# A change to a kernel

A Trainium2 kernel in raw Bass. Each change is traced through the code before it is run; then its result is given, and at the end why.

## The inputs

From the reference program:

~~~python
kernel_name = 'mk_adaln_d2_jaxref_r8_abd6d9'
~~~

The reference program's inputs, by name, type and shape:

~~~text
L0_attn_x: float32 [1, 1024, 256]
L0_attn_Wq: float32 [2048, 256]
L0_attn_Wk: float32 [512, 256]
L0_attn_Wv: float32 [512, 256]
L0_attn_Wo: float32 [256, 2048]
L0_attn_q_scale: float32 [128]
L0_attn_k_scale: float32 [128]
L0_ffn_w_gate: float32 [256, 64]
L0_ffn_w_shared_up: float32 [256, 128]
L0_ffn_w_shared_down: float32 [64, 256]
L0_ffn_w_up: float32 [64, 256, 64]
L0_ffn_w_down: float32 [64, 32, 256]
L0_c: float32 [1, 256]
L0_wmod: float32 [256, 1536]
L1_attn_log_A_diag: float32 [128]
L1_attn_B_mat: float32 [128, 256]
L1_attn_C_mat: float32 [256, 128]
L1_attn_D_vec: float32 [256]
L1_attn_ln_w: float32 [256]
L1_attn_ln_b: float32 [256]
L1_ffn_gate_weight: float32 [8, 256]
L1_ffn_gate_up_proj: float32 [8, 1024, 256]
L1_ffn_down_proj: float32 [8, 256, 512]
L1_c: float32 [1, 256]
L1_wmod: float32 [256, 1536]
~~~

## The kernel

This version passes the check below. Parts that the changes do not touch are left out, as marked.

~~~python
import concourse.bass as bass
from concourse import mybir
from contextlib import ExitStack
F32 = mybir.dt.float32
F32R = mybir.dt.float32r
BF16 = mybir.dt.bfloat16
I32 = mybir.dt.int32
U32 = mybir.dt.uint32
ALU = mybir.AluOpType
ACT = mybir.ActivationFunctionType
AX = mybir.AxisListType
P = 128
T, D = 1024, 256
NT = T // P
KC = D // P
NG, HPG, HD = 4, 4, 128
E0, H0, TOPK0, CAP = 64, 32, 6, 128
HS = 64
E1, H1, TOPK1 = 8, 512, 2
EPT0 = P // H0
IT0 = E0 // EPT0
NSTATE = 128
QKV = HPG * HD + 2 * HD
PAIRS = TOPK1 * NT
# ... lines 25 to 31 stand in the diff
ROUTE1 = (1, 3)
NBL = (T // 2 * TOPK1 + LEFT_OVER + E1 * (SLOTS1 - 1)) // SLOTS1
NB1 = NBE + NBL
# ... lines 35 to 37 left out
MASKED = -1e30
# ... lines 39 to 55 left out
UNITS = 2 * (1 + IT0)
NW = 7
NC0 = 4
SUMS = (0, 6)
# ... lines 60 to 116 left out
        for k, u, j0, nb in prob_blocks_at(n):
# ... lines 118 to 154 left out
def program(nc, x_d, w_attn_d, w_out_d, qk_scale_d, gate0_d, ffn0_d, c_d, wmod_d, const_d,
            ssm_vec_d, bmat_d, cmat_d, lnwb_d, gate1_d, gate_up_d, down1_d, out_d, wt0_d, rows1_d, first_rows1_d, sums1_d):
    ctx = ExitStack()
    def sem(name):
        return ctx.enter_context(nc.semaphore(name))
    def keep(name, shape, dt=F32):
        return ctx.enter_context(nc.sbuf_tensor(name, shape, dt))
    with ctx:
# ... lines 163 to 186 left out
        def stage(*specs):
            with ExitStack() as s:
                return [s.enter_context(nc.sbuf_tensor(name, shape, dt)) for name, shape, dt in specs]
# ... lines 190 to 195 left out
        def weights(name, shape, dt=F32):
            return first_layer.enter_context(nc.sbuf_tensor(name, shape, dt))
        wqkv_hi = weights("wqkv_hi", [P, KC, QKV], F32R)
        (wqkv_raw,) = stage(("wqkv_raw", [P, KC, QKV], F32))
        (wqkv_lo,) = stage(("wqkv_lo", [P, KC, QKV], F32R))
        weights("under_wqkv", [P, KC, QKV])
        q_f = weights("q_f", [P, 2, HPG * HD])
        k_f = weights("k_f", [P, 4, HD])
        sq = weights("sq", [P, HPG * HD])
        sqk = weights("sqk", [P, HD])
        (const,) = stage(("const", [P, 4 * P + 1], F32))
        qT_hi, qT_lo = [], []
        for c in range(2):
            qT_hi.append(weights(f"qT_hi{c}", [P, HPG, 512], F32R))
            qT_lo.append(weights(f"qT_lo{c}", [P, HPG, 512], F32R))
        kT_hi = weights("kT_hi", [P, 3, 512], F32R)
        kT_lo = weights("kT_lo", [P, 3, 512], F32R)
        wo_hi = weights("wo_hi", [P, HPG, D], F32R)
        (wo_raw,) = stage(("wo_raw", [P, HPG, D], F32))
        (wo_lo,) = stage(("wo_lo", [P, HPG, D], F32R))
        weights("under_wo", [P, HPG, D])
        (v_hi, v_lo, prob, pT_hi, pT_lo, oT_hi, oT_lo, r_sb, o_f, mx, negb, rsum, rinv, rqs, gabs) = stage(
            ("v_hi", [P, 16, HD], F32R), ("v_lo", [P, 16, HD], F32R),
            ("prob", [P, 3, T], F32),
            ("pT_hi", [P, NUNITS, 4, 512], F32R), ("pT_lo", [P, NUNITS, 4, 512], F32R),
            ("oT_hi", [P, HPG, 512], F32R), ("oT_lo", [P, HPG, 512], F32R),
            ("r_sb", [P, 2, 512], F32), ("o_f", [P, 512], F32),
            ("mx", [P, 2], F32), ("negb", [P, 2], F32), ("rsum", [P, 2, 4], F32), ("rinv", [P, 2, 4], F32),
            ("rqs", [P, NT, HPG], F32), ("gabs", [P, 2, D], F32))
        _, wmod, _, hT_a, _, xn_a, wmod1_t = stage(
# ... lines 226 to 229 left out
        HT = NT // 2
        xn_h = keep("xn_h", [P, HT, D])
# ... lines 232 to 236 left out
        ws = keep("ws", [P, HT, E0])
        wc = keep("wc", [P, HT, E0])
        sel_b = keep("sel_b", [P, NT, E0], BF16)
        top = keep("top", [P, NT, 8])
        topi = keep("topi", [P, NT, 8], U32)
        topf = keep("topf", [P, NT, 8])
# ... lines 243 to 258 stand in the diff
            ("ends", [P, 4, E1], F32), ("count_i", [P, 2, E1], I32), ("pos_i", [P, 2, PAIRS], I32),
            ("in_block", [P, PAIRS], F32), ("block_at", [P, PAIRS], F32), ("block_end", [P, NBL, E1], F32),
            ("owner", [P, NBL], F32), ("code", [P, NBL], F32), ("token_f", [P, NBL], I32), ("empty", [P, NBL], F32),
# ... lines 262 to 268 stand in the diff
        xn_r = keep("xn_r", [P, NT, D])
        wdn = keep("wdn", [P, E1, H1 // P, D])
        wgate1 = keep("wgate1", [P, KC, E1])
# ... lines 272 to 277 stand in the diff
        a_t = keep("a_t", [P, 1])
# ... lines 279 to 284 stand in the diff
        key1, sig1, place1, out1 = eights(key), eights(sig), eights(ws), eights(eq)
        ps = ctx.enter_context(nc.psum_tensor("ps", [P, 8, 512], F32))
        (setup_loaded, x_loaded, consts_ready, c_tanh, c_ready, mod_done, mod_ready, vec_step, ln_normed,
# ... lines 288 to 291 left out
         wo_scaled, y_added, kv_projected, key_sums, keys_copied, q_sums, r_spread, r_copied, o_normed) = [sem(n) for n in (
# ... lines 293 to 298 left out
        (gate_loaded, logits_done, logits_exp, shifted, sel_ready, counted, wc_ready,
         wc_transposed, wT_ready, wT_stored, w_ready, up_done, silu_done, gated, weighted,
         hid_hi_done, hid_lo_done, down_done, ssm_loaded, a_step, u_done, scanned, hc_done, z_ready,
         z_transposed, stored) = [sem(n) for n in (
            "gate_loaded logits_done logits_exp shifted sel_ready counted wc_ready "
            "wc_transposed wT_ready wT_stored w_ready up_done silu_done gated weighted "
            "hid_hi_done hid_lo_done down_done ssm_loaded a_step u_done scanned hc_done z_ready "
            "z_transposed stored").split()]
        w_raw_in = [sem(f"w_raw_in{b}") for b in range(NW)]
        wbc_in = [sem(f"wbc_in{b}") for b in range(NC0)]
# ... lines 309 to 314 stand in the diff
         xgT_ready, gate_done, value_done, fa1_done, hid1_done, hid_transposed, hidT_ready, expert_done,
         y_ready) = [sem(n) for n in (
            "w1_loaded rows_stored chosen_ready counted1 map_ready mapped slots_ready owners_ready xg_transposed "
            "xgT_ready gate_done value_done fa1_done hid1_done hid_transposed hidT_ready expert_done "
            "y_ready").split()]
        w_scaled = sem("w_scaled")
        one_ready = sem("one_ready")
        first_mod_loaded = sem("first_mod_loaded")
        rest_mod_loaded = sem("rest_mod_loaded")
        mod1_loaded = sem("mod1_loaded")
        mod_copied = sem("mod_copied")
        banks_marked = sem("banks_marked")
        x_in_sum = sem("x_in_sum")
        gate_up_done = sem("gate_up_done")
        places_ready = sem("places_ready")
        first_rows_stored = sem("first_rows_stored")
        c_loaded = sem("c_loaded")
        scales_loaded = sem("scales_loaded")
        x_rest_loaded = sem("x_rest_loaded")
        gates0_ready = sem("gates0_ready")
        cols_done = sem("cols_done")
        cols_copied = sem("cols_copied")
        sums_read = sem("sums_read")
        shift_ready = sem("shift_ready")
        rows_normed = sem("rows_normed")
        key_copied = sem("key_copied")
        x_kept = sem("x_kept")
        gates1_ready = sem("gates1_ready")
        x_shifted = sem("x_shifted")
# ... lines 344 to 349 left out
        def _(sp):
            sp.dma_start(ccol[:], c_d).then_inc(c_loaded, 16)
            sp.dma_start(wmod[:, :, 0:2 * D], wmod_d[:, 0, :, 0:2 * D]).then_inc(first_mod_loaded, 16)
            sp.dma_start(const[:], const_d).then_inc(setup_loaded, 16)
            sp.dma_start(wqkv_raw[:], w_attn_d[0]).then_inc(wqkv_raw_in, 16)
            sp.dma_start(qks[:], qk_scale_d).then_inc(scales_loaded, 16)
            sp.dma_start(wmod[:, :, 2 * D:], wmod_d[:, 0, :, 2 * D:]).then_inc(rest_mod_loaded, 16)
            sp.dma_start(wo_raw[:], w_out_d[0]).then_inc(wo_raw_in, 16)
            sp.dma_start(wmod1_t[:], wmod_d[:, 1, :, :]).then_inc(mod1_loaded, 16)
            for g in range(NG):
                if g < NG - 1:
                    sp.wait_ge(projected, g * NT + NT)
                    sp.dma_start(wqkv_raw[:], w_attn_d[g + 1]).then_inc(wqkv_raw_in, 16)
                if g > 0:
                    sp.wait_ge(wo_done, g * 4)
                    sp.dma_start(wo_raw[:], w_out_d[g]).then_inc(wo_raw_in, 16)
            def load_weights(u):
# ... lines 367 to 374 stand in the diff
                h, i = divmod(u, 1 + IT0)
                k = combine_loads[0]
                combine_loads[0] += 1
                if k >= NC0:
                    sp.wait_ge(weighted, weighted_by(k - NC0))
                sp.wait_ge(wT_stored, 16 * h + 16)
                sp.dma_start(wbc[:, k % NC0, :], rows0[i - 1][:, 512 * h:512 * h + 512].unsqueeze(1).to_broadcast(
                    [EPT0, H0, 512])).then_inc(wbc_in[k % NC0], 16)
            sp.wait_ge(scored, STEPS - PHASE)
            sp.wait_ge(square_sums, PHASES * 4)
            sp.wait_ge(key_sums, PHASES * 4)
            sp.dma_start(wgate[:], gate0_d).then_inc(gate_loaded, 16)
            for u in range(3):
                load_weights(u)
            sp.wait_ge(scored, STEPS)
            for u in range(3, 4):
                load_weights(u)
            sp.wait_ge(y_added, 4 * NG)
# ... lines 393 to 396 left out
            sp.dma_start(svec[:], ssm_vec_d).then_inc(ssm_loaded, 16)
            sp.dma_start(bT[:], bmat_d).then_inc(ssm_loaded, 16)
            sp.dma_start(cT[:], cmat_d).then_inc(ssm_loaded, 16)
            sp.dma_start(lnwb[:], lnwb_d.unsqueeze(0).to_broadcast([P, 2, D])).then_inc(ssm_loaded, 16)
            sp.dma_start(wgate1[:], gate1_d).then_inc(ssm_loaded, 16)
            for u in range(4, UNITS):
                if u + 3 >= NW and u + 3 < UNITS:
                    load_weights(u + 3)
                if u % (1 + IT0):
                    load_combine(u)
# ... lines 407 to 423 stand in the diff
                sp.dma_start(sums1_rows[:, 4 * h:4 * h + 4, :], x[:, 4 * h:4 * h + 4, :]).then_inc(x_in_sums, 16)
            sp.dma_start(sums1_d[T:T + SLOTS1, :], x[:, 0, :]).then_inc(x_in_sums, 16)
            for b in range(NYO):
                sp.wait_ge(yo_out[b], 16 * len(range(b, NB1, NYO)))
            sp.dma_start(out_d.rearrange("(p t) d -> p (t d)", p=P),
                         sums1_d[0:T, :].rearrange("(p t) d -> p (t d)", p=P)).then_inc(stored, 16)
            sp.wait_ge(stored, 16)
        @block.gpsimd
        def _(pool):
# ... lines 433 to 457 left out
            def scale_down(u):
                b = u % NW
                pool.wait_ge(w_raw_in[b], 16 * (u // NW) + 16)
# ... lines 461 to 467 left out
            def shifted_rows(h):
                pool.wait_ge(gates1_ready, 2)
                pool.wait_ge(x_kept, 2 * h + 2)
                nc.gpsimd.tensor_tensor(x_b[:, 4 * h:4 * h + 4, :], x[:, 4 * h:4 * h + 4, :],
                                        lnwb[:, 1:2, :].to_broadcast([P, HT, D]), ALU.add).then_inc(x_shifted, 1)
# ... lines 473 to 529 left out
            for b in range(NXG):
                if b == 3:
                    pool.wait_ge(ln_normed, NT + 2)
# ... lines 533 to 544 left out
        def _(act):
# ... lines 546 to 557 left out
            nc.scalar.activation(iota[:], const[:, 3 * P:4 * P], ACT.Copy).then_inc(consts_ready, 1)
# ... lines 559 to 567 left out
            def modulate(k, layer, col, kc, bank):
                act.wait_ge(ln_transposed, 4 + 2 * k + kc + 1)
                nc.scalar.activation(hT_h[:, kc, :], ps[:, bank, :], ACT.Identity,
                                     bias=modc[:, layer, col + kc:col + kc + 1],
                                     scale=opc[:, layer, col + 2 + kc:col + 3 + kc]).then_inc(h_full, 1)
# ... lines 573 to 606 left out
            def keep_rows(h):
                act.wait_ge(sums_read, h + 1)
                for r in range(2):
                    nc.scalar.activation(x[:, 4 * h + 2 * r:4 * h + 2 * r + 2, :].rearrange("p r d -> p (r d)"),
                                         ps[:, SUMS[h] + r, :], ACT.Copy).then_inc(x_kept, 1)
            def weights_high(u):
                b = u % NW
                act.wait_ge(w_scaled, u + 1)
                nc.scalar.activation(w_sp[:, b, 0, :], w_raw[:, b, 1, :], ACT.Copy).then_inc(w_high, 1)
# ... lines 616 to 640 left out
            def keys_values(j, bank):
# ... lines 642 to 644 left out
                nc.scalar.activation(v_hi[:, j % 16, :], ps[:, bank, HD:2 * HD], ACT.Copy).then_inc(v_split, 1)
                act.wait_ge(key_sums, j + 1)
            def queries(j, bank):
# ... lines 648 to 650 left out
                nc.scalar.activation(sq[:], ps[:, bank, :], ACT.Square).then_inc(squares, 1)
# ... lines 652 to 671 left out
            for n in range(FIRST, LAST):
# ... lines 673 to 705 left out
                if m is not None:
                    act.wait_ge(o_normed, m + 1)
                    if m >= HPG and m % HPG == 0:
                        act.wait_ge(wo_done, 2 * (m // HPG))
                    nc.scalar.activation(oT_hi[:, m % HPG, :], o_f[:], ACT.Copy).then_inc(oT_hi_done, 1)
            def gate_half(u):
# ... lines 712 to 714 left out
                nc.scalar.activation(fa[:, u % 2, :], ps[:, UPS[u % 2], :], ACT.Silu).then_inc(silu_done, 1)
            def gated_high(u):
                act.wait_ge(weighted, u + 1)
                if u >= 2:
                    act.wait_ge(down_done, u - 1)
                nc.scalar.activation(hid_hi[:, u % 2, :], fc[:, u % 2, :], ACT.Copy).then_inc(hid_hi_done, 1)
# ... lines 721 to 724 left out
            for u in range(UNITS):
# ... lines 726 to 744 left out
                if u == 16:
                    combine_out(1, SUMS[1])
                if u == 18:
# ... lines 748 to 776 stand in the diff
                    act.wait_ge(value_done, b - 1)
                for kc in range(KC):
# ... lines 779 to 781 left out
            def hidden_in(b):
                act.wait_ge(hid_transposed, b + 1)
                if b >= 2:
# ... lines 785 to 791 stand in the diff
                    if b >= 2:
                        act.wait_ge(hid1_done, b - 1)
                    nc.scalar.activation(fa1[:, b % 2, :], ps[:, GATE1, :], ACT.Silu).then_inc(fa1_done, 1)
                if b > 0:
# ... lines 796 to 805 stand in the diff
                    chances(1)
        @block.vector
        def _(dve):
# ... lines 809 to 850 left out
            def normalise(src, dst, tiles):
                for t in tiles:
                    nc.vector.tensor_scalar(dst[:, t % dst.shape[1], :], src(t), mv[:, t, 0:1], rs_y[:, LNC + t:LNC + t + 1],
                                            ALU.subtract, ALU.mult).then_inc(ln_normed, 1)
# ... lines 855 to 940 left out
            def keys_values(j, bank):
# ... lines 942 to 944 left out
                nc.vector.tensor_copy(k_f[:, j % 4, :], ps[:, bank, 0:HD]).then_inc(keys_copied, 1)
# ... lines 946 to 1080 left out
            def gate(u):
# ... lines 1082 to 1087 left out
                if i == 0:
                    nc.vector.tensor_tensor(fc[:, u % 2, :], fa[:, u % 2, :], value, ALU.mult).then_inc(weighted, 1)
                else:
                    k = IT0 * h + i - 1
                    nc.vector.tensor_tensor(value, fa[:, u % 2, :], value, ALU.mult).then_inc(gated, 1)
                    dve.wait_ge(gated, k + 1)
                    dve.wait_ge(wbc_in[k % NC0], 16 * (k // NC0) + 16)
# ... lines 1095 to 1107 left out
            def layer_out_stats(h):
                dve.wait_ge(down_done, (1 + IT0) * (h + 1))
# ... lines 1110 to 1118 left out
            def state_rows(h):
                for mc in range(KC):
                    dve.wait_ge(hc_done, 2 * h + mc + 1)
                    nc.vector.scalar_tensor_tensor(zT[:, mc, :], hT_h[:, mc, :], opd[:, mc:mc + 1],
                                                   ps[:, SUMS[h] + 1 - mc, :], ALU.mult, ALU.add).then_inc(z_ready, 1)
            def state_stats(h):
                link(stats(sums_of(h), tiles_of(h), lambda t: dve.wait_ge(z_transposed, 2 * h + (t % 4) // 2 + 1)))
# ... lines 1126 to 1137 left out
            def route_shift(h, bank):
                s = slice(4 * h, 4 * h + 4)
                shape = [P, HT, E1]
                dve.wait_ge(logits_done, 3 + h)
                lg = ps[:, bank, 0:HT * E1].rearrange("p (t e) -> p t e", t=HT)
                link(nc.vector.reduce_max(rsm[:, 0, s], lg, AX.X))
                nc.vector.tensor_tensor(sig1[:, s, :], lg, rsm[:, 0, s].unsqueeze(2).to_broadcast(shape),
                                        ALU.subtract).then_inc(shifted, 1)
            def route(h):
# ... lines 1147 to 1160 left out
                experts = iota[:, 0:E1].unsqueeze(1).to_broadcast(shape)
                for k in range(TOPK1):
                    ins = nc.vector.tensor_tensor(chosen[:, s, k, :], experts, topf[:, s, k:k + 1].to_broadcast(shape),
                                                  ALU.is_equal)
# ... lines 1165 to 1170 stand in the diff
                                             rsm[:, 2, s].unsqueeze(1).to_broadcast([P, TOPK1, HT]), ALU.mult))
            def earlier(i, tiles):
                return ps[:, ROUTE1[i], tiles[0] * E1:(tiles[-1] + 1) * E1].rearrange("p (t e) -> p t e", e=E1)
            def block_starts(sizes):
                link(nc.vector.tensor_tensor_scan(ends[:, 1, :], one[:].to_broadcast([P, E1]), sizes, 0.0, ALU.mult,
                                                  ALU.add))
                link(nc.vector.tensor_tensor(ends[:, 2, :], ends[:, 1, :], sizes, ALU.subtract))
            def early_blocks():
# ... lines 1179 to 1216 left out
            def pair_places(nt):
                for k in range(TOPK1):
                    ins = nc.vector.tensor_tensor(placed[:, 0:nt, k, :], chosen[:, 0:nt, k, :], place1[:, 0:nt, :],
                                                  ALU.mult)
                link(ins)
                np_ = TOPK1 * nt
                link(nc.vector.reduce_sum(at_pair[:, 0:np_], placed[:, 0:nt, :, :].rearrange("p t k e -> p (t k) e"),
                                          AX.X))
                link(nc.vector.tensor_copy(pos_i[:, 0, 0:np_], at_pair[:, 0:np_]))
                link(nc.vector.tensor_scalar(pos_i[:, 1, 0:np_], pos_i[:, 0, 0:np_], SLOTS1 - 1, None,
                                             ALU.bitwise_and))
                link(nc.vector.tensor_copy(in_block[:, 0:np_], pos_i[:, 1, 0:np_]))
                link(nc.vector.tensor_tensor(block_at[:, 0:np_], at_pair[:, 0:np_], in_block[:, 0:np_], ALU.subtract))
            def pair_map(nt, nb):
                np_ = TOPK1 * nt
                link(nc.vector.tensor_tensor(block_eq[:, 0:np_, 0:nb],
                                             iota128[:, 0:nb].unsqueeze(1).to_broadcast([P, np_, nb]),
                                             block_at[:, 0:np_].unsqueeze(2).to_broadcast([P, np_, nb]), ALU.is_equal))
                nc.vector.tensor_scalar(block_hot[:, 0:np_, 0:nb], block_eq[:, 0:np_, 0:nb], row_id[:, 0:1], None,
                                        ALU.mult)
                for k in range(TOPK1):
                    pair_no = iota[:, 1 + k * NT:1 + k * NT + nt].unsqueeze(2).to_broadcast([P, nt, nb])
                    nc.vector.tensor_tensor(
                        block_hot[:, 0:np_, NBL:NBL + nb].rearrange("p (t k) n -> p t k n", k=TOPK1)[:, :, k, :],
                        block_eq[:, 0:np_, 0:nb].rearrange("p (t k) n -> p t k n", k=TOPK1)[:, :, k, :],
                        pair_no, ALU.mult)
                nc.vector.tensor_tensor(slot_hot[:, 0:np_, :], iota[:].unsqueeze(1).to_broadcast([P, np_, SLOTS1]),
                                        in_block[:, 0:np_].unsqueeze(2).to_broadcast([P, np_, SLOTS1]),
                                        ALU.is_equal).then_inc(map_ready, 1)
            def owners(nb, b0):
                link(nc.vector.tensor_tensor(block_end[:, 0:nb, :], ends[:, 1:2, :].to_broadcast([P, nb, E1]),
                                             iota128[:, 0:nb].unsqueeze(2).to_broadcast([P, nb, E1]), ALU.is_le))
                link(nc.vector.reduce_sum(owner[:, 0:nb], block_end[:, 0:nb, :], AX.X))
                nc.vector.tensor_scalar(owner_i[:, b0:b0 + nb], owner[:, 0:nb], float(E1 - 1), None,
                                        ALU.min).then_inc(owners_ready, 1)
            def slots(i, nb, b0):
                dve.wait_ge(mapped, i + 1)
                cd, hits = code[:, 0:nb], ps[:, ROUTE1[i], MAP_AT[i]:MAP_AT[i] + 2 * nb]
                link(nc.vector.tensor_copy(cd, hits[:, 0:nb]))
                link(nc.vector.scalar_tensor_tensor(cd, hits[:, nb:2 * nb], float(P), cd, ALU.mult, ALU.add))
                link(nc.vector.tensor_scalar(token_f[:, 0:nb], cd, float(T - P), None, ALU.add))
                nc.vector.tensor_scalar(token_i[:, b0:b0 + nb], token_f[:, 0:nb], (T // 2 if i == 0 else T) - 1, None,
                                        ALU.bitwise_and).then_inc(slots_ready, 1)
                dve.wait_ge(slots_ready, i + 1)
                link(nc.vector.tensor_scalar(empty[:, 0:nb], cd, 0.0, spare_row[:, i:i + 1], ALU.is_equal, ALU.mult))
                link(nc.vector.tensor_copy(cd, token_i[:, b0:b0 + nb]))
                nc.vector.tensor_tensor(pair_i[:, b0:b0 + nb], cd, empty[:, 0:nb], ALU.add).then_inc(places_ready, 1)
            def spread_weights(nt, nb):
# ... lines 1265 to 1276 left out
                ins.then_inc(weights_spread, 1)
            def slot_weights(i, nb, b0):
                dve.wait_ge(weights_mapped, i + 1)
# ... lines 1280 to 1283 left out
            for u in range(UNITS):
# ... lines 1285 to 1309 left out
                if u == 16:
                    dve.wait_ge(ssm_loaded, 80)
                    nc.vector.tensor_scalar(opd[:], svec[:, 1:1 + KC], 1.0, None, ALU.add)
                    nc.vector.tensor_tensor(lnwb[:], lnwb[:], gates[:, 2:3, :].to_broadcast([P, 2, D]),
# ... lines 1314 to 1349 stand in the diff
                    link(stats(xt, tiles_of(1)))
            def expert_hidden(b):
                dve.wait_ge(fa1_done, b + 1)
                dve.wait_ge(value_done, b + 1)
                if b >= 2:
                    dve.wait_ge(hid_transposed, b - 1)
                nc.vector.tensor_tensor(hid1[:, b % 2, :], fa1[:, b % 2, :], ps[:, VALUE1, :],
                                        ALU.mult).then_inc(hid1_done, 1)
            def expert_out(b):
                dve.wait_ge(expert_done, b + 1)
                if b >= NYO:
# ... lines 1361 to 1413 stand in the diff
        def _(pe):
            def three(out, w_hi_, w_lo_, m_hi, m_lo, start, stop):
                nc.tensor.matmul(out, w_hi_, m_hi, start=start, stop=False, skip_group_check=True)
                nc.tensor.matmul(out, w_hi_, m_lo, start=False, stop=False, skip_group_check=True)
                return nc.tensor.matmul(out, w_lo_, m_hi, start=False, stop=stop, skip_group_check=True)
            def transpose_input(hf):
                pe.wait_ge(ln_normed, 4 * hf + 4)
# ... lines 1421 to 1486 left out
            def scores(n):
# ... lines 1488 to 1502 left out
                nc.tensor.matmul(ps[:, pair + c, kw - P:kw], ident_b[:], mask_b[:], start=False, stop=True,
                                 skip_group_check=True).then_inc(scored, 1)
# ... lines 1505 to 1524 left out
            def output_rows(y, bank):
                g, p = y // 4, y // 2
                pe.wait_ge(wo_ready, g + 1)
                for h in range(HPG):
                    pe.wait_ge(oT_lo_done, HPG * p + h + 1)
# ... lines 1530 to 1534 left out
            def router(gate, width, bank, col):
# ... lines 1536 to 1540 left out
                ins.then_inc(logits_done, 1)
# ... lines 1542 to 1554 left out
            def mark_banks(h):
                for b in range(SUMS[h], SUMS[h] + 2):
                    for t in range(4):
                        ins = nc.tensor.matmul(ps[:, b, t * P:(t + 1) * P], ident_b[:], mask_b[:], start=(t == 0), stop=(t == 3),
                                               skip_group_check=True)
# ... lines 1560 to 1574 left out
            def down(u):
# ... lines 1576 to 1583 left out
                ins.then_inc(down_done, 1)
            pe.wait_ge(wqkv_ready, 1)
            for n in range(FIRST, LAST):
# ... lines 1587 to 1610 left out
                for kind, index, detail, place in BANK_AT[n]:
                    bank = ROTATING[place % 3]
                    if kind == "kv":
# ... lines 1614 to 1618 left out
                        project(ps[:, bank, 0:2 * HD], index % NT, slice(HPG * HD, QKV)).then_inc(kv_projected, 1)
                    elif kind == "q":
# ... lines 1621 to 1623 left out
                        project(ps[:, bank, :], index % NT, slice(0, HPG * HD)).then_inc(projected, 1)
# ... lines 1625 to 1647 left out
                    elif kind == "rows":
                        bank_free(place)
                        pe.wait_ge(rows_normed, 4)
# ... lines 1651 to 1665 left out
            def state_in(h):
                pe.wait_ge(h_full, 4 + (4 if h == 0 else 8) + 2)
                for kc in range(KC):
                    ins = nc.tensor.matmul(ps[:, SUMS[h], :], bT[:, kc, :], hT_h[:, kc, :], start=(kc == 0),
                                           stop=(kc == KC - 1))
                ins.then_inc(u_done, 1)
            def state_out(h):
                pe.wait_ge(scanned, h + 1)
                for mc in range(KC):
                    nc.tensor.matmul(ps[:, SUMS[h] + 1 - mc, :], cT[:, mc * P:(mc + 1) * P],
                                     hs[:, h * 512:h * 512 + 512], start=True, stop=True).then_inc(hc_done, 1)
            def transpose_state(h):
                pe.wait_ge(z_ready, 2 * h + 2)
                for t in range(HT):
                    for mc in range(KC):
                        ins = nc.tensor.transpose(
                            ps[:, SUMS[h] + t // 2, (t % 2) * D + mc * P:(t % 2) * D + (mc + 1) * P],
                            zT[:, mc, t * P:(t + 1) * P], ident[:])
                    if t % 2:
                        ins.then_inc(z_transposed, 1)
            def both_rows(rows, t0, h):
                for kc in range(KC):
                    transpose_rows(rows, t0, kc, SUMS[h] + kc)
            def count_pairs(h):
                pe.wait_ge(chosen_ready, h + 1)
                bank = ROUTE1[h]
                last = 4 * h + 3
                for t in range(last + 1):
                    for q in range(t + 1):
                        nc.tensor.matmul(ps[:, bank, t * E1:(t + 1) * E1], (before_b if q == t else ones_b)[:],
                                         sel_b[:, q, 0:E1], start=(q == 0), stop=(q == t), skip_group_check=True)
                for q in range(last + 1):
# ... lines 1698 to 1703 stand in the diff
                elif u < UNITS:
                    if u == 1:
                        pe.wait_ge(y_added, 4 * NG)
# ... lines 1707 to 1710 left out
                if u == 5:
                    pe.wait_ge(rows_normed, 8)
                    pe.wait_ge(o_normed, HEADS)
                    both_rows(xn_h, 0, 1)
                if u == 8:
                    pe.wait_ge(h_full, 8)
                    router(wgate, E0, SUMS[1], 0)
                if u == 13:
                    count_chosen(1, SUMS[1] + 1)
                if u == 16:
                    transpose_combine(1, SUMS[1])
# ... lines 1722 to 1769 stand in the diff
                    pe.wait_ge(xgT_ready, KC * b)
                for kc in range(KC):
                    ins = nc.tensor.transpose(ps[:, TOKENS1, kc * P:(kc + 1) * P], xg[:, b % NXG, kc * P:(kc + 1) * P],
# ... lines 1773 to 1788 left out
            def down1(b, e):
# ... lines 1790 to 1792 left out
                for c in range(H1 // P):
                    ins = nc.tensor.matmul(ps[:, DOWN1, 0:D], hidT[:, b % 2, c, :],
                                           wdn[:, bass.ds(e, 1), c, :].rearrange("p a d -> p (a d)"),
# ... lines 1796 to 1805 stand in the diff
                    if b == NBE:
                        pe.wait_ge(owners_ready, 2)
                    e = pe.value_load(owner_i[0:1, b:b + 1], min_val=0, max_val=E1 - 1)
# ... lines 1809 to 1828 stand in the diff
                if b < NB1:
                    if b >= 1:
# ... lines 1831 to 1838 stand in the diff
                    down1(b - 1, before)
                before = e
def kernel(L0_attn_x, L0_attn_Wq, L0_attn_Wk, L0_attn_Wv, L0_attn_Wo, L0_attn_q_scale, L0_attn_k_scale,
# ... lines 1842 to 1872 left out
    const = np.concatenate([np.eye(P), np.where(n[None, :] > n[:, None], MASKED, 0.0), n[:, None] < n[None, :],
                            np.broadcast_to(n, (P, P)), n[:, None]], axis=1).astype(np.float32)
    ins = {
        "x": a(L0_attn_x).reshape(T, D),
        "w_attn": np.stack(w_attn), "w_out": np.stack(w_out),
        "qk_scale": np.stack([a(L0_attn_q_scale), a(L0_attn_k_scale)], axis=1),
        "gate0": k_on_partitions(a(L0_ffn_w_gate)), "ffn0": np.stack(ffn0),
        "c": np.concatenate([a(L0_c).reshape(KC, P).T, a(L1_c).reshape(KC, P).T], axis=1),
# ... lines 1881 to 1888 left out
    ins = {k: np.ascontiguousarray(v) for k, v in ins.items()}
# ... lines 1890 to 1899 left out
~~~

## The check

Each version is built for the chip and then run in the instruction-level simulator with its race detector on. The run must end, and the outputs must be finite and agree with the reference within bounds. A version can fail by a data race, a semaphore race, a deadlock, NaN or inf, wrong values, a read of memory that it has not written, or a refusal by the build. The simulator fills memory that was never written with NaN and refuses most reads of bytes that still belong to an earlier tile.

## Change 1, to the kernel above

~~~diff
--- before.py
+++ after.py
@@ -25,7 +25,8 @@
 SLOTS1 = P
 NBE = 8
 LEFT_OVER = 256
-FIRST_LATE = 4
+FIRST_LATE = 5
+TB1 = T // 2 // SLOTS1
 MAP_AT = (128, 256)
 WEIGHTS_AT = (320, 352)
 TOKENS1, HIDDEN1, DOWN1, GATE1, VALUE1 = 0, 1, 2, 4, 5
@@ -243,16 +244,16 @@
         rsm = keep("rsm", [P, 4, NT])
         wgate = keep("wgate", [P, KC, E0])
         wT = keep("wT", [E0, 512])
-        w_sp, wbc, fa, _, _, _, fc, hid_hi, hid_lo = stage(
-            ("w_sp", [P, NW, 2, 6 * P], F32R), ("wbc", [P, NC0, 512], F32), ("fa", [P, 2, 512], F32),
-            ("beside_expert", [P, 2 * 256], F32), ("last_expert", [P, 8 * 256], F32), ("beside_fa", [P, 2, 512], F32),
-            ("fc", [P, 2, 512], F32), ("hid_hi", [P, 2, 512], F32R), ("hid_lo", [P, 2, 512], F32R))
-        (w_raw,) = stage(("w_raw", [P, NW, 2, 6 * P], F32))
-        (wgu, chosen, placed, at_pair, fill, fill_key, picked, fill_top, taken,
+        _, wbc, _, w_sp, _, hid_hi, hid_lo, fc = stage(
+            ("first_experts", [P, 16 * 256], F32), ("wbc", [P, NC0, 512], F32), ("beside_wbc", [P, 2 * 256], F32),
+            ("w_sp", [P, NW, 2, 6 * P], F32R), ("beside_places", [P, 896], F32),
+            ("hid_hi", [P, 2, 512], F32R), ("hid_lo", [P, 2, 512], F32R), ("fc", [P, 2, 512], F32))
+        _, w_raw = stage(("beside_raw", [P, 26 * 256], F32), ("w_raw", [P, NW, 2, 6 * P], F32))
+        (wgu, _, chosen, placed, at_pair, fill, fill_key, picked, fill_top, taken,
          ends, count_i, pos_i, in_block, block_at, block_end, owner, code, token_f, empty, token_i, pair_i, owner_i,
-         wpair, wslot, spare_row, fa1, hid1, _, slot_hot, block_hot, block_eq,
+         wpair, wslot, spare_row, fa1, hid1, _, block_hot, block_eq,
          pw_top, pw_rest, block_w) = stage(
-            ("wgu", [P, E1, KC * 2 * H1], F32),
+            ("wgu", [P, E1, KC * 2 * H1], F32), ("beside_last_w", [P, 4 * 256], F32),
             ("chosen", [P, NT, TOPK1, E1], F32), ("placed", [P, NT, TOPK1, E1], F32), ("at_pair", [P, PAIRS], F32),
             ("fill", [P, E1, 4], F32), ("fill_key", [P, E1, 4], F32), ("picked", [P, E1, 4], F32),
             ("fill_top", [P, 8], F32), ("taken", [P, E1], F32),
@@ -262,7 +263,7 @@
             ("token_i", [P, NB1], I32), ("pair_i", [P, NB1], I32), ("owner_i", [P, NB1], I32),
             ("wpair", [P, TOPK1, NT], F32), ("wslot", [P, NB1], F32),
             ("spare_row", [P, 2], F32), ("fa1", [P, 2, H1], F32), ("hid1", [P, 2, H1], F32),
-            ("beside_hid_lo", [P, 1208 - NB1 - 2], F32), ("slot_hot", [P, PAIRS, SLOTS1], BF16), ("block_hot", [P, PAIRS, 2 * NBL], BF16),
+            ("beside_fc", [P, 1056], F32), ("block_hot", [P, PAIRS, 2 * NBL], BF16),
             ("block_eq", [P, PAIRS, NBL], F32), ("pw_top", [P, NT, TOPK1], BF16), ("pw_rest", [P, 2, NT, TOPK1], F32),
             ("block_w", [P, PAIRS, 3, NBL], BF16))
         keep("under_layers", [P, 88 * 256])
@@ -272,6 +273,7 @@
         bT = keep("bT", [P, KC, NSTATE])
         cT = keep("cT", [P, D])
         hs = keep("hs", [P, T])
+        (slot_hot,) = stage(("slot_hot", [P, PAIRS, SLOTS1], BF16))
         zT = keep("zT", [P, KC, 512])
         lnwb = keep("lnwb", [P, 2, D])
         svec = keep("svec", [P, 1 + KC])
@@ -279,6 +281,7 @@
         a_disc = keep("a_disc", [P, 1])
         opd = keep("opd", [P, KC])
         x_b = keep("x_b", [P, NT, D])
+        fa = keep("fa", [P, 2, 512])
         wmod1 = [wmod1_t[:, kc, :] for kc in range(KC)]
         def eights(t):
             return t[:].rearrange("p t e -> p (t e)")[:, 0:NT * E1].rearrange("p (t e) -> p t e", e=E1)
@@ -309,6 +312,7 @@
         w_high = sem("w_high")
         xg_in = [sem(f"xg_in{b}") for b in range(NXG)]
         yo_out = [sem(f"yo_out{b}") for b in range(NYO)]
+        w1_last = sem("w1_last")
         x_final, x_in_sums, weights_spread, weights_mapped = [sem(n) for n in (
             "x_final x_in_sums weights_spread weights_mapped").split()]
         (w1_loaded, rows_stored, chosen_ready, counted1, map_ready, mapped, slots_ready, owners_ready, xg_transposed,
@@ -367,8 +371,8 @@
                 if u >= NW:
                     sp.wait_ge(down_done, u - NW + 1)
                 sp.dma_start(w_raw[:, u % NW, 1, :], ffn0_d[u % (1 + IT0)]).then_inc(w_raw_in[u % NW], 16)
-            def load_gate_up(e):
-                sp.dma_start(wgu[:, e, :], gate_up_d[:, e, :]).then_inc(w1_loaded, 16)
+            def load_gate_up(e, loaded=w1_loaded):
+                sp.dma_start(wgu[:, e, :], gate_up_d[:, e, :]).then_inc(loaded, 16)
             rows0 = wt0_d.rearrange("(i e) t -> i e t", e=EPT0)
             combine_loads = [0]
             def load_combine(u):
@@ -407,17 +411,20 @@
                 if 6 <= u < 6 + 3 * E1 and u % 3 == 0:
                     e = (u - 6) // 3
                     sp.dma_start(wdn[:, e, :, :], down1_d[:, e, :, :]).then_inc(w1_loaded, 16)
-                if u == 28:
-                    load_gate_up(7)
-            for e in range(3):
-                sp.wait_ge(down_done, UNITS - 4 + e)
-                load_gate_up(e)
+                if u in (25, 28):
+                    load_gate_up((u - 25) // 3)
+            sp.wait_ge(down_done, 29)
+            load_gate_up(3)
+            sp.wait_ge(down_done, 31)
+            load_gate_up(4)
+            sp.wait_ge(down_done, 32)
+            load_gate_up(5)
             sp.wait_ge(weighted, UNITS)
-            load_gate_up(5)
+            load_gate_up(2)
+            sp.wait_ge(down_done, 33)
             load_gate_up(6)
             sp.wait_ge(down_done, UNITS)
-            load_gate_up(3)
-            load_gate_up(4)
+            load_gate_up(7, w1_last)
             sums1_rows = sums1_d[0:T, :].rearrange("(t p) d -> p t d", p=P)
             for h in range(2):
                 sp.wait_ge(x_final, h + 1)
@@ -748,29 +755,26 @@
                     rows_into_sums(1)
                 if u == 19:
                     keep_rows(0)
-                if u == 20:
+                if u == 19:
                     act.wait_ge(x_kept, 2)
                     normalise_rows(3, tiles_of(0))
-                if u == 21:
+                if u == 20:
                     act.wait_ge(h_lo, 8)
                     for kc in range(KC):
                         modulate(2, 1, 0, kc, SUMS[0] + kc)
-                if u == 28:
+                if u == 27:
                     normalise_rows(4, tiles_of(0), last=True)
                     store_rows(0, 16)
-                if u == 29:
+                if u == 28:
                     act.wait_ge(z_ready, 2)
                     for kc in range(KC):
                         modulate(3, 1, 4, kc, SUMS[0] + kc)
-                if u == 31:
+                if u == 29:
                     chances(0)
                 gated_high(u)
             keep_rows(1)
             act.wait_ge(x_kept, 4)
             normalise_rows(5, (6, 7))
-            act.wait_ge(logits_done, 3)
-            for kc in range(KC):
-                modulate(4, 1, 0, kc, SUMS[1] + kc)
             def tokens_in(b):
                 act.wait_ge(xg_transposed, b + 1)
                 if b >= 2:
@@ -785,7 +789,10 @@
                     act.wait_ge(expert_done, b - 1)
                 nc.scalar.activation(hidT[:, b % 2, :, :].rearrange("p c s -> p (c s)"), ps[:, HIDDEN1, :],
                                      ACT.Copy).then_inc(hidT_ready, 1)
+            act.wait_ge(logits_done, 3)
             tokens_in(0)
+            for kc in range(KC):
+                modulate(4, 1, 0, kc, SUMS[1] + kc)
             for b in range(NB1 + 1):
                 if b < NB1:
                     act.wait_ge(gate_done, b + 1)
@@ -796,10 +803,10 @@
                     hidden_in(b - 1)
                 if b + 1 < NB1:
                     tokens_in(b + 1)
-                if b == 2:
+                if b == 3:
                     normalise_rows(6, (6, 7), last=True)
                     store_rows(1, 20)
-                if b == 3:
+                if b == 4:
                     act.wait_ge(z_ready, 4)
                     for kc in range(KC):
                         modulate(5, 1, 4, kc, SUMS[1] + kc)
@@ -1165,6 +1172,8 @@
                 link(ins)
                 nc.vector.tensor_tensor(sel_b[:, s, 0:E1], chosen[:, s, 0, :], chosen[:, s, 1, :],
                                         ALU.add).then_inc(chosen_ready, 1)
+            def pair_weights(h):
+                s = slice(4 * h, 4 * h + 4)
                 link(nc.vector.tensor_tensor(rsm[:, 2, s], top[:, s, 0], top[:, s, 1], ALU.add))
                 link(nc.vector.reciprocal(rsm[:, 2, s], rsm[:, 2, s]))
                 link(nc.vector.tensor_tensor(wpair[:, :, s], top[:, s, 0:TOPK1].rearrange("p t k -> p k t"),
@@ -1314,36 +1323,40 @@
                                             ALU.mult).then_inc(gates1_ready, 1)
                 if u == 18:
                     layer_out_stats(0)
-                if u == 19:
                     variances(tiles_of(0))
                     root_steps(tiles_of(0))
                     shifts(tiles_of(0))
-                if u == 22:
+                if u == 21:
                     dve.wait_ge(gates1_ready, 2)
                     scan(0)
+                if u == 22:
+                    state_rows(0)
                 if u == 23:
-                    state_rows(0)
+                    state_stats(0)
                 if u == 24:
-                    state_stats(0)
-                if u == 25:
                     variances(tiles_of(0))
                     root_steps(tiles_of(0))
                     state_weighted(0)
-                if u == 26:
+                if u == 25:
                     state_added(0)
                     link(stats(xt, tiles_of(0)))
-                if u == 27:
+                if u == 26:
                     variances(tiles_of(0))
                     root_steps(tiles_of(0))
                     shifts(tiles_of(0))
+                if u == 29:
+                    route_shift(0, SUMS[0])
+                    route(0)
                 if u == 30:
-                    route_shift(0, SUMS[0])
+                    pair_weights(0)
+                    early_blocks()
                 if u == 31:
-                    route(0)
+                    pair_places(HT)
+                    owners(NBE, 0)
                 if u == 32:
-                    early_blocks()
-                if u == 33:
-                    pair_places(HT)
+                    pair_map(HT, NBE)
+                if u == UNITS - 1:
+                    slots(0, NBE, 0)
                 gated_low(u)
                 if u == 0:
                     dve.wait_ge(y_added, 4 * NG)
@@ -1361,53 +1374,53 @@
                     dve.wait_ge(yo_out[b % NYO], 16 * (b // NYO))
                 nc.vector.scalar_tensor_tensor(yo[:, b % NYO, :], ps[:, DOWN1, 0:D], wslot[:, b:b + 1],
                                                gates[:, 3, :], ALU.mult, ALU.mult).then_inc(y_ready, 1)
-            pair_map(HT, NBE)
             layer_out_stats(1)
-            slots(0, NBE, 0)
             variances(tiles_of(1))
             root_steps(tiles_of(1))
             shifts(tiles_of(1))
             dve.wait_ge(x_kept, 3)
             normalise(xt, xn_h, (4, 5))
-            owners(NBE, 0)
             spread_weights(HT, NBE)
             scan(1)
-            state_rows(1)
             slot_weights(0, NBE, 0)
             expert_hidden(0)
+            state_rows(1)
             state_stats(1)
             variances(tiles_of(1))
             root_steps(tiles_of(1))
+            expert_hidden(1)
+            expert_out(0)
             state_weighted(1)
             state_added(1)
-            expert_hidden(1)
-            expert_out(0)
+            expert_hidden(2)
             link(stats(xt, tiles_of(1)))
             variances(tiles_of(1))
             root_steps(tiles_of(1))
             shifts(tiles_of(1))
             normalise(xt, xn_r, (4, 5))
-            expert_hidden(2)
             expert_out(1)
             expert_hidden(3)
+            expert_out(2)
+            expert_hidden(4)
             route_shift(1, SUMS[1])
             route(1)
-            expert_out(2)
+            expert_out(3)
+            pair_weights(1)
             late_blocks()
-            expert_hidden(4)
+            expert_hidden(5)
             pair_places(NT)
-            expert_out(3)
+            expert_out(4)
             pair_map(NT, NBL)
-            expert_hidden(5)
+            expert_hidden(6)
             owners(NBL, NBE)
-            expert_out(4)
+            expert_out(5)
             slots(1, NBL, NBE)
-            for b in range(6, NB1):
+            for b in range(7, NB1):
                 expert_hidden(b)
                 expert_out(b - 1)
-                if b == 6:
+                if b == 7:
                     spread_weights(NT, NBL)
-                if b == 7:
+                if b == 8:
                     slot_weights(1, NBL, NBE)
             expert_out(NB1 - 1)
         @block.tensor
@@ -1698,6 +1711,23 @@
                     ins = nc.tensor.matmul(ps[:, bank, (NT + h) * E1:(NT + h + 1) * E1], ones_b[:], sel_b[:, q, 0:E1],
                                            start=(q == 0), stop=(q == last), skip_group_check=True)
                 ins.then_inc(counted1, 1)
+            def map_slots(i, nt, nb):
+                pe.wait_ge(map_ready, i + 1)
+                hits = ps[:, ROUTE1[i], MAP_AT[i]:MAP_AT[i] + 2 * nb].rearrange("p (a n) -> p a n", a=2)
+                np_ = TOPK1 * nt
+                for j in range(np_):
+                    ins = nc.tensor.matmul(hits, slot_hot[:, j, :],
+                                           block_hot[:, j, :].rearrange("p (a n) -> p a n", a=2)[:, :, 0:nb],
+                                           start=(j == 0),
+                                           stop=(j == np_ - 1), skip_group_check=True)
+                ins.then_inc(mapped, 1)
+            def map_weights(i, nt, nb):
+                pe.wait_ge(weights_spread, i + 1)
+                sums = ps[:, ROUTE1[i], WEIGHTS_AT[i]:WEIGHTS_AT[i] + 3 * nb].rearrange("p (a n) -> p a n", a=3)
+                for j in range(TOPK1 * nt):
+                    ins = nc.tensor.matmul(sums, slot_hot[:, j, :], block_w[:, j, :, 0:nb], start=(j == 0),
+                                           stop=(j == TOPK1 * nt - 1), skip_group_check=True)
+                ins.then_inc(weights_mapped, 1)
             for u in range(UNITS + 2):
                 if u == 0:
                     mark_banks(0)
@@ -1722,48 +1752,28 @@
                 if u == 18:
                     pe.wait_ge(wT_ready, 2)
                     mark_banks(1)
-                if u == 21:
+                if u == 20:
                     pe.wait_ge(rows_normed, 12)
                     pe.wait_ge(x_kept, 2)
                     both_rows(xn_h, 0, 0)
+                if u == 21:
+                    state_in(0)
                 if u == 22:
-                    state_in(0)
+                    state_out(0)
                 if u == 23:
-                    state_out(0)
-                if u == 24:
                     transpose_state(0)
-                if u == 29:
+                if u == 28:
                     pe.wait_ge(rows_normed, 16)
                     both_rows(xn_r, 0, 0)
-                if u == 30:
+                if u == 29:
                     pe.wait_ge(h_full, 12)
                     router(wgate1, E1, SUMS[0], 0)
-                if u == 32:
+                if u == 30:
                     count_pairs(0)
+                if u == UNITS - 1:
+                    map_slots(0, HT, NBE)
                 if u >= 2:
                     down(u - 2)
-            def map_slots(i, nt, nb):
-                pe.wait_ge(map_ready, i + 1)
-                hits = ps[:, ROUTE1[i], MAP_AT[i]:MAP_AT[i] + 2 * nb].rearrange("p (a n) -> p a n", a=2)
-                np_ = TOPK1 * nt
-                for j in range(np_):
-                    ins = nc.tensor.matmul(hits, slot_hot[:, j, :],
-                                           block_hot[:, j, :].rearrange("p (a n) -> p a n", a=2)[:, :, 0:nb],
-                                           start=(j == 0),
-                                           stop=(j == np_ - 1), skip_group_check=True)
-                ins.then_inc(mapped, 1)
-            def map_weights(i, nt, nb):
-                pe.wait_ge(weights_spread, i + 1)
-                sums = ps[:, ROUTE1[i], WEIGHTS_AT[i]:WEIGHTS_AT[i] + 3 * nb].rearrange("p (a n) -> p a n", a=3)
-                for j in range(TOPK1 * nt):
-                    ins = nc.tensor.matmul(sums, slot_hot[:, j, :], block_w[:, j, :, 0:nb], start=(j == 0),
-                                           stop=(j == TOPK1 * nt - 1), skip_group_check=True)
-                ins.then_inc(weights_mapped, 1)
-            map_slots(0, HT, NBE)
-            pe.wait_ge(rows_normed, 18)
-            pe.wait_ge(ln_normed, NT + 2)
-            pe.wait_ge(x_kept, 4)
-            both_rows(xn_h, 0, 1)
             def tokens(b):
                 pe.wait_ge(xg_in[b % NXG], 16 * (b // NXG + 1))
                 if b >= 1:
@@ -1796,10 +1806,12 @@
                                            start=(c == 0), stop=(c == H1 // P - 1))
                 ins.then_inc(expert_done, 1)
             tokens(0)
-            state_in(1)
-            map_weights(0, HT, NBE)
+            pe.wait_ge(rows_normed, 18)
+            pe.wait_ge(ln_normed, NT + 2)
+            pe.wait_ge(x_kept, 4)
+            both_rows(xn_h, 0, 1)
             pe.wait_ge(owners_ready, 1)
-            pe.wait_ge(w1_loaded, 16 * 2 * E1)
+            pe.wait_ge(w1_loaded, 16 * (2 * E1 - 1))
             before = None
             for b in range(NB1 + 1):
                 if b < NB1:
@@ -1809,20 +1821,25 @@
                     pe.wait_ge(xgT_ready, KC * (b + 1))
                     if b >= 1:
                         pe.wait_ge(fa1_done, b)
-                    if b == 6:
+                    if b == NBE - TB1:
+                        pe.wait_ge(w1_last, 16)
+                    if b == 7:
                         map_slots(1, NT, NBL)
                     if b == 8:
                         map_weights(1, NT, NBL)
                     half_up(b, e, 0, GATE1, gate_done)
                 if b == 0:
-                    state_out(1)
+                    state_in(1)
+                    map_weights(0, HT, NBE)
                 if b > 0:
                     hidden(b - 1)
                 if b + 1 < NB1:
                     tokens(b + 1)
+                if b == 1:
+                    transpose_state(1)
+                if b == 5:
+                    count_pairs(1)
                 if b == 4:
-                    count_pairs(1)
-                if b == 3:
                     pe.wait_ge(rows_normed, 20)
                     pe.wait_ge(ln_normed, NT + 4)
                     both_rows(xn_r, 4, 1)
@@ -1831,8 +1848,8 @@
                         pe.wait_ge(hid1_done, b)
                     half_up(b, e, 1, VALUE1, value_done)
                 if b == 0:
-                    transpose_state(1)
-                if b == 3:
+                    state_out(1)
+                if b == 4:
                     pe.wait_ge(h_full, 16)
                     router(wgate1, E1, SUMS[1], 0)
                 if b > 0:
~~~

### Trace

1. Hunks in order.
 - Constants: FIRST_LATE 4→5, and TB1 = 512 // 128 = 4.
 - First stage: w_sp, wbc, hid_hi, hid_lo and fc move; fa leaves it.
 - w_raw gets a 26 KiB pad before it.
 - Second stage: pads change and slot_hot leaves it, to be staged over zT. fa becomes a keep after x_b.
 - w1_last is new. Expert loads are reordered, and expert 7 signals w1_last.
 - ACT, DVE and PE move layer-1 work one or more units earlier in the first half. They move it one block later in the second half.
 - route splits off pair_weights. map_slots and map_weights are defined earlier.

2. Sizes: EPT0 = 4, IT0 = 16, UNITS = 34, NBL = (1024 + 256 + 1016) // 128 = 17, NB1 = 25. Offsets in KiB from stage base B:
 - first_experts 0–16, wbc 16–24, pad 24–26, w_sp 26–68 (7 slots of 6)
 - places pad 68–71.5, hid_hi to 75.5, hid_lo to 79.5, fc to 83.5
 - w_raw 26–68, the same bytes as w_sp. wgu is 0–64 with 8 per expert.

3. Do the expert loads wait for the right units?
 - Expert 3 (24–32) covers slot 0, last u=28; the wait is `down_done, 29`.
 - Expert 4 (32–40) covers slots 1 and 2, u=29 and 30; wait 31.
 - Expert 5 covers slots 2 and 3, u=31; wait 32.
 - Expert 2 is wbc; the wait is `weighted, UNITS`.
 - Expert 6 covers slots 3 and 4, u=32; wait 33.
 - Expert 7 (56–64) covers slots 5 and 6, u=33; wait 34.
 Each one matches. Experts 0 and 1 lie under no first-stage tensor but the pad `first_experts`.

4. Counts: 8 wdn loads and 7 wgu loads give 15, equal to `16 * (2 * E1 - 1)`. Expert 7 is waited for at b = NBE - TB1 = 4. One expert receives at most 512 early pairs, so 4 blocks. If the eight early blocks are in expert order, expert 7 cannot own a block before 4. early_blocks is left out, so the exact filling is not visible.

5. Does block_hot, written at u=32, touch fc?
 - The small tensors total 3272 B unpadded. Adding 8192 and 4224 gives 15688, below fc's end at 15872, so 184 B would overlap.
 - With tensors padded to 32 B they total 3520, and block_hot starts at 15936, clear by 64.
 - The old layout under the same two readings gives 16188 and 16448 against hid_lo's end at 16384. That fits the padded reading. The places pad (3584) also holds 3520. The padding rule itself is not printed; no fault is claimed.

6. slot_hot and zT are both 4 KiB at one address.
 - pair_map(0) writes at u=32, after state_stats(0) at u=23 has waited `z_transposed`.
 - state_rows(1) waits hc_done from state_out(1). PE issues that after `map_weights(0, HT, NBE)`, and the Trainium skill's tensor-engine page has matmuls completing in program order.
 - pair_map(NT) comes after state_stats(1).

7. Loop cycles.
 - At u=33 DVE waits mapped ≥ 1. PE's map_slots needs map_ready from DVE u=32, which lies earlier, and it precedes down(31).
 - In the late part, slots(1) waits mapped 2 from PE b=7. PE reaches it with hid1_done 6, and expert_hidden(6) precedes slots(1). tokens(8) then follows the slots. No cycle appears.

8. fa1 and hid1 (71.4–79.4) lie over hid_hi and hid_lo. ACT writes fa1 only after gate_done, which PE issues after down(33). Ordered.

9. w_sp and w_raw moved from B+0 to B+26, yet the first loads keep their old guards: `sp.wait_ge(scored, STEPS - PHASE)`, square_sums, key_sums, then `for u in range(3): load_weights(u)`. Only u=3 waits `scored, STEPS`. Do slots 0–2 now fall on bytes that the last attention phase still reads?

10. First-layer offsets in KiB: wqkv_hi 0–6, under_wqkv 6–12, q_f 12–16, k_f 16–18, sq 18–20, sqk to 20.5, qT_hi0 to 28.5, qT_lo0 to 36.5, qT_hi1 to 44.5, qT_lo1 to 52.5, kT_hi to 58.5, kT_lo to 64.5, then wo, v and prob. The old guards fit a target below 36.5: projections finished, squares finished, the c=0 half scored.

11. Where is B? If first_layer is closed before xn_h, the later keeps start at its base. The printed ones are xn_h 4, ws 1, wc 1, sel_b 1, top/topi/topf 0.75, rsm 0.125, wgate 0.5 and wT 2, so B is at least about 10.4. Old slots 0–2 at B to B+18 stay under 36.5 for B up to 18.5. Keeping both layers alive would need the first layer's 72.5 beside under_layers 88, wdn 32 and the rest, which is more than the usable space of about 208 KiB. The closing line itself is left out.

12. New slots 0–2 cover B+26 to B+44. With B from 10.4 to 18.5 this is 36.4–54.4 up to 44.5–62.5, which is inside qT_hi1, qT_lo1 and kT. Scores of the last phase read them until scored reaches STEPS, and the load may start at STEPS - PHASE. No wait on SP between those points mentions the last phase's scores; square_sums and key_sums concern the projections. So the w_raw DMA write and PE's reads of qT[1] and kT are unordered.

13. fa at the high end is written after gate_up_done of u=0, issued after all output_rows. Its address and the final space total cannot be formed from the printed lines.

14. Weighing: the later-phase reordering, expert loads and slot_hot reuse all close. The fault met first is the early w_raw load into live query and key tiles, a write that nothing orders with PE's reads. It rests on the inferred base of the second-layer buffers. The forecast is a data race. The next risk is space or the hidden early_blocks.

Verdict before the run: it fails with a data race (chance of passing: 40 in 100).

### Result

The version failed with a data race.

~~~text
RaceCondition: Single-core race (core 0)
WRITE(w_raw) without proper synchronization with prior op READ(kT_hi) which is PE instruction #2514, but this WRITE is only synchronized with PE instructions through #2506. The current op is SDMA packets on HWDGE queue of SP (qSPDynamicHW) engines 0,1,2,3,4,5,6,7,8,9,10,11,12,13,14,15 (#16 on engine 0).
Prior Instruction I-9149 :  PE Matmult out=[dt.float32@ps_set:[[4096, 128], [1, 512]]] in=[dt.float32r@kT_hi_set:[[1536, 128], [1, 512]], dt.float32r@qT_lo1_set:[[2048, 128], [1, 128]]] start_tensor_calc=False stop_tensor_calc=False tile_size=(128, 128) tile_position=(0, 0) 
Current Instruction I-77 :  SP DMACopy out=[dt.float32@w_raw_set+2304:[[10752, 128], [1, 768]]] in=[dt.float32@in_ffn0_set+98304:[[768, 128], [1, 768]]] queue=qSPDynamicHW mode=Copy oob_is_err=True cce_op=AluOpType.bypass single_packet=False ant_dge_precooked=True  update:S[w_raw_in1]+=16
~~~

## Trying a fix

Steps 9 to 12 found this fault: the write of `w_raw_in1` is u=1, and PE's read of `kT_hi`, #2514, belongs to the last scores. A hit there needs B above 14.5 KiB. Then slot 3, B+47 to B+50, also reaches `wo_hi` at 64.5. Loads 0 to 2 need `scored, STEPS`; load 3 needs the last output rows.

~~~diff
--- before.py
+++ after.py
@@ -389,10 +389,10 @@
             sp.wait_ge(key_sums, PHASES * 4)
             sp.dma_start(wgate[:], gate0_d).then_inc(gate_loaded, 16)
+            sp.wait_ge(scored, STEPS)
             for u in range(3):
                 load_weights(u)
-            sp.wait_ge(scored, STEPS)
+            sp.wait_ge(y_added, 4 * NG)
             for u in range(3, 4):
                 load_weights(u)
-            sp.wait_ge(y_added, 4 * NG)
             for u in range(4, NW):
                 load_weights(u)
~~~

After `scored, STEPS` no score reads `qT` or `kT`, and `y_added, 4 * NG` follows the last reads of `wo_hi`. The new risk is a deadlock: where the pool and ACT scale and copy units 0 to 3 is left out, and a call placed before work that these counts need would block. The moved `fa` and `fc` may also hide a second overlap with first-layer tiles. A pass is somewhat more likely than not. Chance of passing: 56 in 100.

The patched version deadlocked.

~~~text
DeadlockException: Deadlock detected!
simulate(): machine quiescent with 45 timeline(s) still parked — deadlock:
  core 0 I-2183: parked on SemWait { wait: SyncWait { sync_type: semaphore, id: 139, ant_name: Some("p_transposed"), wait_mode: sem_ge_imm, wait_value: Some(173), wait_reg: None }, receive_overhead_ns: 4 }
  core 0 I-398: parked on SemWait { wait: SyncWait { sync_type: semaphore, id: 181, ant_name: Some("w_raw_in0"), wait_mode: sem_ge_imm, wait_value: Some(16), wait_reg: None }, receive_overhead_ns: 35 }
  core 0 I-400: parked on DeviceAcquire { device: Engine { engine: Pool, component: WAIT_STAGE }, role: OTHER, parts: DeviceParts { mask: 65535, mode: 0 } }
  core 0 I-402: parked on DeviceAcquire { device: Engine { engine: Pool, component: WAIT_STAGE }, role: OTHER, parts: DeviceParts { mask: 65535, mode: 0 } }
[cut]
~~~

### A second try, on top of the first

The first try's cause stands, but its patch fell short. Instruction I-398 is parked on `w_raw_in0` for 16, likely the `scale_down(0)` that the pool runs inside the attention loop. SP now issues that load only after `scored, STEPS`, which the parked pool likely holds back, as `p_transposed` at 173 also suggests. The rest of the message is cut. With the pool's wait left where it is, load 0 must therefore stay early, so its bytes must be dead early: the move of `w_raw` and `w_sp` from B to B+26 is the line at fault. A repair puts both back at B and restores the load order. `wbc` goes to 48 to 56. Expert 7 is then free early, 5 waits for down 28, 0 to 2 for 30 to 32, 6 for `weighted`, and 3 and 4, over slot 5, for `UNITS`, so PE counts all 16 loads at the start.

~~~diff
--- before.py
+++ after.py
@@ -27,5 +27,4 @@
 LEFT_OVER = 256
 FIRST_LATE = 5
-TB1 = T // 2 // SLOTS1
 MAP_AT = (128, 256)
 WEIGHTS_AT = (320, 352)
@@ -245,9 +244,9 @@
         wgate = keep("wgate", [P, KC, E0])
         wT = keep("wT", [E0, 512])
-        _, wbc, _, w_sp, _, hid_hi, hid_lo, fc = stage(
-            ("first_experts", [P, 16 * 256], F32), ("wbc", [P, NC0, 512], F32), ("beside_wbc", [P, 2 * 256], F32),
-            ("w_sp", [P, NW, 2, 6 * P], F32R), ("beside_places", [P, 896], F32),
+        w_sp, _, wbc, _, _, hid_hi, hid_lo, fc = stage(
+            ("w_sp", [P, NW, 2, 6 * P], F32R), ("beside_raw", [P, 6 * 256], F32), ("wbc", [P, NC0, 512], F32),
+            ("last_expert", [P, 12 * 256], F32), ("beside_places", [P, 896], F32),
             ("hid_hi", [P, 2, 512], F32R), ("hid_lo", [P, 2, 512], F32R), ("fc", [P, 2, 512], F32))
-        _, w_raw = stage(("beside_raw", [P, 26 * 256], F32), ("w_raw", [P, NW, 2, 6 * P], F32))
+        (w_raw,) = stage(("w_raw", [P, NW, 2, 6 * P], F32))
         (wgu, _, chosen, placed, at_pair, fill, fill_key, picked, fill_top, taken,
          ends, count_i, pos_i, in_block, block_at, block_end, owner, code, token_f, empty, token_i, pair_i, owner_i,
@@ -313,5 +312,4 @@
         xg_in = [sem(f"xg_in{b}") for b in range(NXG)]
         yo_out = [sem(f"yo_out{b}") for b in range(NYO)]
-        w1_last = sem("w1_last")
         x_final, x_in_sums, weights_spread, weights_mapped = [sem(n) for n in (
             "x_final x_in_sums weights_spread weights_mapped").split()]
@@ -372,6 +370,6 @@
                     sp.wait_ge(down_done, u - NW + 1)
                 sp.dma_start(w_raw[:, u % NW, 1, :], ffn0_d[u % (1 + IT0)]).then_inc(w_raw_in[u % NW], 16)
-            def load_gate_up(e, loaded=w1_loaded):
-                sp.dma_start(wgu[:, e, :], gate_up_d[:, e, :]).then_inc(loaded, 16)
+            def load_gate_up(e):
+                sp.dma_start(wgu[:, e, :], gate_up_d[:, e, :]).then_inc(w1_loaded, 16)
             rows0 = wt0_d.rearrange("(i e) t -> i e t", e=EPT0)
             combine_loads = [0]
@@ -389,10 +387,10 @@
             sp.wait_ge(key_sums, PHASES * 4)
             sp.dma_start(wgate[:], gate0_d).then_inc(gate_loaded, 16)
-            sp.wait_ge(scored, STEPS)
             for u in range(3):
                 load_weights(u)
-            sp.wait_ge(y_added, 4 * NG)
+            sp.wait_ge(scored, STEPS)
             for u in range(3, 4):
                 load_weights(u)
+            sp.wait_ge(y_added, 4 * NG)
             for u in range(4, NW):
                 load_weights(u)
@@ -412,18 +410,16 @@
                     e = (u - 6) // 3
                     sp.dma_start(wdn[:, e, :, :], down1_d[:, e, :, :]).then_inc(w1_loaded, 16)
-                if u in (25, 28):
-                    load_gate_up((u - 25) // 3)
-            sp.wait_ge(down_done, 29)
-            load_gate_up(3)
-            sp.wait_ge(down_done, 31)
-            load_gate_up(4)
-            sp.wait_ge(down_done, 32)
+                if u == 25:
+                    load_gate_up(7)
+            sp.wait_ge(down_done, 28)
             load_gate_up(5)
+            for e in range(3):
+                sp.wait_ge(down_done, UNITS - 4 + e)
+                load_gate_up(e)
             sp.wait_ge(weighted, UNITS)
-            load_gate_up(2)
-            sp.wait_ge(down_done, 33)
             load_gate_up(6)
             sp.wait_ge(down_done, UNITS)
-            load_gate_up(7, w1_last)
+            load_gate_up(3)
+            load_gate_up(4)
             sums1_rows = sums1_d[0:T, :].rearrange("(t p) d -> p t d", p=P)
             for h in range(2):
@@ -1812,5 +1808,5 @@
             both_rows(xn_h, 0, 1)
             pe.wait_ge(owners_ready, 1)
-            pe.wait_ge(w1_loaded, 16 * (2 * E1 - 1))
+            pe.wait_ge(w1_loaded, 16 * 2 * E1)
             before = None
             for b in range(NB1 + 1):
@@ -1822,6 +1818,4 @@
                     if b >= 1:
                         pe.wait_ge(fa1_done, b)
-                    if b == NBE - TB1:
-                        pe.wait_ge(w1_last, 16)
                     if b == 7:
                         map_slots(1, NT, NBL)
~~~

The early loads again take the bytes and waits of the passing kernel, so both the race and the deadlock should close. The first stage still ends at 83.5 KiB, and eight `wdn` plus eight `wgu` loads give 16. What stays open is what the first fault hid: the moved `fa` and `fc`, which may cover first-layer tiles, the hidden space total, and the reordered later layer. A pass is a little more likely than not. Chance of passing: 62 in 100.

The patched version passed the check.

The pass confirms the old placement with the old guards for loads 0 to 3; it was not run on a chip. The patch cures the fault. It gives up the change's placement of `w_raw`, `w_sp` and `wbc`, two early expert loads and expert 7's late wait: experts 3 and 4 load last and PE waits for all. No run tested the expert waits alone. That the pool needs load 0 early was guessed at left-out lines.

## Why change 1 failed

The rule, from code and message: where engine instructions read the bytes that a DMA overwrites, the wait before the DMA must cover the last of them. Before the change the same early loads likely fell at or below the end of `qT_lo0`, on bytes whose readers the three guards cover.

The deadlock gives a second rule: a load cannot wait for a count that is reached only after another engine has got past its own wait for that load. If the pool's wait for load 0 stands where the second try places it, on left-out lines, a later guard alone cannot work: either the bytes must be free early, or the pool's wait must move later as well.

The architecture page of the Trainium skill says that engines synchronize only through semaphores, so on a chip the weights could replace live keys. Wrong output there is not run.

The trace in hindsight. Step 12 decided it, on steps 9 to 11. Its "New slots 0–2 cover B+26 to B+44" is true of the slots, but the DMA writes only `w_raw[:, u % NW, 1, :]`: B+29–32, B+35–38 and B+41–44. Step 11 rested on left-out lines and inferred B from 10.4 to 18.5; if the layout sum holds, the reported overlap puts B between 14.5 and 23.5. The trace stopped at slots 0–2, though by the same sum slot 3 had moved onto `wo_hi` as well; no message names that overlap. The messages name neither the padding doubt of step 5 nor the space doubt of step 13, and the patched version keeps the `fa` line. It no longer rests on the block order of step 4, since PE waits for every expert before the first block.

To carry over. When an overlaid buffer is moved to a new offset, recompute which earlier tensors lie under each early DMA load and check that the unchanged semaphore wait covers the last reader of each. Before making that wait later, check that no engine it depends on waits for the load before it has done the work that the wait counts.
